# A change to a kernel

A Trainium2 kernel in raw Bass. Each change is traced through the code before it is run; then its result is given, and at the end why.

## The inputs

From the reference program:

~~~python
kernel_name = 'mk_gnn_resnorm_d2_gnn_r32_b1bfe8'
~~~

The reference program's inputs, by name, type and shape:

~~~text
x: float32 [3125, 16]
src: int32 [100000]
dst: int32 [100000]
edge_attr_16: float32 [100000, 16]
L0_gnn_W_msg: float32 [16, 256]
L0_gnn_b_msg: float32 [256]
L0_gnn_W_attn: float32 [16, 256]
L0_gnn_b_attn: float32 [256]
L1_gnn_eps1: float32 []
L1_gnn_w1a: float32 [16, 16]
L1_gnn_b1a: float32 [16]
L1_gnn_w1b: float32 [16, 16]
L1_gnn_b1b: float32 [16]
L1_gnn_eps2: float32 []
L1_gnn_w2a: float32 [16, 16]
L1_gnn_b2a: float32 [16]
L1_gnn_w2b: float32 [16, 16]
L1_gnn_b2b: float32 [16]
~~~

## The kernel

This version passes the check below. Parts that the changes do not touch are left out, as marked.

~~~python
from contextlib import ExitStack
import concourse.bass as bass
from concourse import mybir
F32 = mybir.dt.float32
BF16 = mybir.dt.bfloat16
FP16 = mybir.dt.float16
I32 = mybir.dt.int32
ALU = mybir.AluOpType
ACT = mybir.ActivationFunctionType
AX = mybir.AxisListType
P = 128
N = 3125
E = 100000
F = 16
C = F * F
NT = -(-N // P)
NP = NT * P
G = 8
PAIRS = G // 2
GROUPS = (E + N * (G - 1)) // G
T = -(-GROUPS // (3 * P)) * 3
S = T * P
ROW = 132
H0 = 100
WORDS = ROW // 2
KROWS = 100
SR = 256
SROWS = -(-E // SR)
ENDS = 2 * T
WIN = 20
NW = NP // WIN
WG = 16
CW = WIN * NT
EU = 3
UNITS = -(-E // (EU * P))
RT = E // (EU * P) + NW
RC = -(-RT // P)
LOOPS = ((E // G) // (3 * P) + 1, T // 3)
BIG = 2.0 ** 100
FAR = 3.0e38
HBLK = G * P
NBLK = -(-E // HBLK)
HST = 5
HCH = 7
HPRE = 9
HSTEPS = 96
PREP = 8
PP = 125
PC = E // PP // PREP
EPS = 1e-5
EXACT = 256
BLOCKS = [(n0, min(512, NP - n0)) for n0 in range(0, NP, 512)]
NB = len(BLOCKS)
assert NBLK <= HSTEPS + 2 and HSTEPS <= 3 * LOOPS[0] and GROUPS <= S and PP * PC * PREP == E and NW % WG == 0 and NW * WIN == NP
def ge(eng, sema, value):
    if not isinstance(value, int) or value > 0:
        eng.wait_ge(sema, value)
def program(nc, x, src, dst, ef, w_msg, b_msg, w_att, b_att, gin, out):
    with ExitStack() as ctx:
        def sem(name):
            return ctx.enter_context(nc.semaphore(name))
        def sb(name, shape, dt, at=ctx):
            return at.enter_context(nc.sbuf_tensor(name, shape, dt))
        def dram(name, shape, dt):
            return nc.dram_tensor(name, shape, dt).ap()
# ... lines 66 to 75 left out
        ends_sums_d = dram("ends_sums_d", (T, 2, 2 * C), F32)
        node_sums = dram("node_sums", (NP, 2 * C), F32)
        fence_d = dram("fence_d", (2, S), BF16)
        full_d = dram("full_d", (NW, P, CW), F32)
        extra_d = dram("extra_d", (3 * F, NP), F32)
        quad = ctx.enter_context(nc.psum_tensor("quad", [P, 4, 512], F32))
        bank = [quad[:, i, :] for i in range(4)] + [ctx.enter_context(nc.psum_tensor(f"bank{i}", [P, 512], F32)) for i in range(4, 8)]
        turned = bank[4][:, :].bitcast(BF16)
        identf = sb("identf", [P, P], F32)
        identb = sb("identb", [P, P], BF16)
        iotaf = sb("iotaf", [P, P], F32)
        ones_row = sb("ones_row", [1, P], F32)
        w500 = sb("w500", [P, NW], F32)
        wst = sb("wst", [KROWS, 2 * C], BF16)
        counts = sb("counts", [1, 3], I32)
        minus_f = sb("minus_f", [P, P], F32)
        ends_no = sb("ends_no", [P, ENDS], F32)
        ends_fence = sb("ends_fence", [P, ENDS + 1], F32)
        ends_run = sb("ends_run", [P, ENDS], F32)
        ends_row = sb("ends_row", [1, ENDS], I32)
        ends_node = sb("ends_node", [T, 2], I32)
        ends_at = sb("ends_at", [T, 2], F32)
# ... lines 98 to 117 left out
        pads = sb("pads", [P, G * WORDS], F32, setup)
# ... lines 119 to 168 left out
        fence = sb("fence", [P, 2, S], BF16, levels)
# ... lines 170 to 174 left out
        level1 = ExitStack()
# ... lines 176 to 178 left out
        em = sb("em", [P, 3, G, F, 2, F], F32, level1)
        mx = sb("mx", [P, 2, F, F], F32, level1)
        gmax = sb("gmax", [P, 3, C], F32, level1)
        run_max = sb("run_max", [P, 3, 2, P], F32, level1)
        run_hot = sb("run_hot", [P, 3, P], F32, level1)
        spb = sb("spb", [P, 3, 2 * C], F32, level1)
        estc = sb("estc", [P, 3], I32, level1)
        nodec = sb("nodec", [P, 3], I32, level1)
        level1.close()
        level2 = ExitStack()
        ends_top = sb("ends_top", [P, 2, T, 2], F32, level2)
        ends_sums = sb("ends_sums", [T, 2, 2 * C], F32, level2)
        ends_hot = sb("ends_hot", [T, 2, ENDS], F32, level2)
        ends_out = sb("ends_out", [T, 2, 2 * C], F32, level2)
        acc = sb("acc", [P, NT, 2 * C], F32, level2)
# ... lines 194 to 205 left out
        left = sb("left", [P, CW], BF16, ginx)
# ... lines 207 to 253 left out
            "ln_var ln_sd x1_ready hot_ready hot_used "
            "win_ps win_ev gin_in xs_ready conv_ps conv_ev xt_ps xt_ev hid_ps hid_ev map2 lsm_e lsm_s lsm_l "
            "y_ready out_done zero_ready iters_bcast units_ready src_out left_made left_ready "
            "left_or left_out left_past any_ready any_turned flag_ready zeros_out left_in left_ps left_kept "
            "sums_out extra_in agg_ready h_ready iotas_ready fetched").split()]
        (
            runs_ready, runs_turned, ends_ready, ends_out_d, ends_in, ends_rows, ends_rows_out, ends_rows_in, zeros_set, run_hot_ready, run_scanned,
            row_copied, ends_clear, scan_done, runs_subtracted, ends_kept, ends_sums_in, ends_less, ends_factor, ends_turned, ends_scaled, ends_added, ends_evicted, ends_set
        ) = [sem(n) for n in (
            "runs_ready runs_turned ends_ready ends_out_d ends_in ends_rows ends_rows_out ends_rows_in zeros_set run_hot_ready run_scanned "
            "row_copied ends_clear scan_done runs_subtracted ends_kept ends_sums_in ends_less ends_factor ends_turned ends_scaled ends_added ends_evicted ends_set").split()]
        node_in = [sem(f"node_in{i}") for i in range(5)]
        ends_spilled = [sem(f"ends_spilled{i}") for i in range(3)]
        ef_ld = [sem(f"ef_ld{i}") for i in range(2)]
        rows_out = [sem(f"rows_out{i}") for i in range(2)]
        blk_in = [sem(f"blk_in{i}") for i in range(3)]
        spill_out = [sem(f"spill_out{i}") for i in range(3)]
# ... lines 271 to 273 left out
        def blocks_by(t):
            return min(NBLK, HPRE + 89 * t // 96)
        def load_src(eng, c):
            n = min(HCH, E // HBLK - c * HCH)
            part = src[c * HCH * HBLK:(c * HCH + n) * HBLK].rearrange("(c p j) -> p c j", p=P, j=G)
            eng.dma_start(src_ring[:, c % 2, 0:n, :], part).then_inc(src_ld[c % 2], 16)
            if n < HCH:
                rest = E - (c * HCH + n) * HBLK
                eng.dma_start(src_ring[0:rest // G, c % 2, n, :], src[E - rest:E].rearrange("(p j) -> p j", j=G)).then_inc(src_ld[c % 2], 16)
        def sources(b, j, n):
            return blk_f[:, b, j:j + n, H0 // 2:WORDS]
        def scores(b, j, n):
            return em[:, b, j:j + n, :, 0, :].rearrange("p j i o -> p (j i) o")
        def messages(b, j, n):
            return em[:, b, j:j + n, :, 1, :].rearrange("p j i o -> p (j i) o")
        def loops(eng):
            return eng.value_load(counts[0:1, 0:1], min_val=LOOPS[0] - 3, max_val=LOOPS[1] - 3) + 3
        def dense_windows(eng):
            return eng.value_load(counts[0:1, 2:3], min_val=0, max_val=NW - 1) + 1
        def window_iters(engine, v):
            return nc.values_load_multi_w_load_instructions(win_iter[0:1, bass.ds(WG * v, WG + 1)], [engine], min_val=0,
                                                            max_val=RT)[1]
        block = ctx.enter_context(nc.Block())
        @block.sync
        def _(sp):
# ... lines 299 to 312 left out
            sp.dma_start(edge_rows[E:E + G, :].rearrange("(a e) r -> a (e r)", a=1),
                         pads[0:1, 0:G * WORDS]).then_inc(x_out, 16)
            def keep_h(n):
                sp.wait_ge(h_got[n % HST], 16 * G * (n // HST + 1))
                first, past = n * HBLK, min((n + 1) * HBLK, E)
                for c in range(first * PREP // E, (past - 1) * PREP // E + 1):
                    sp.wait_ge(rows_out[c % 2], 16 * (c // 2 + 1))
                with nc.allow_non_contiguous_dma(reason="the 16 numbers of a source at the end of each edge's row"):
                    sp.dma_start(edge_rows[first:past, H0 // 2:WORDS].rearrange("(p j) f -> p j f", j=G),
                                 h_stage[0:(past - first) // G, n % HST, :, :]).then_inc(h_out[n % HST], 16)
                if n % HCH == HCH - 1 and n // HCH + 2 < NBLK // HCH:
                    load_src(sp, n // HCH + 2)
# ... lines 325 to 341 left out
            sp.dma_start(gt[:, :, :], group_table.rearrange("(t p) k -> t p k", p=P)).then_inc(table_in, 16)
            sp.wait_ge(fence_ready, 1)
            sp.dma_start(fence_d.rearrange("a (t p) -> t a p", p=P), fence_r[:, :, :]).then_inc(fence_out, 16)
            sp.wait_ge(ends_ready, 1)
            sp.dma_start(ends_owner_d.rearrange("(t a) -> t a", a=2), ends_pair[:, :]).then_inc(ends_out_d, 16)
            sp.wait_ge(fence_out, 16)
            sp.dma_start(fence[:, :, :].rearrange("p a s -> p (a s)"),
                         fence_d.rearrange("(b a) s -> b (a s)", b=1).to_broadcast([P, 2 * S])).then_inc(fence_in, 16)
            sp.wait_ge(ends_out_d, 16)
            sp.dma_start(ends_own[:, :], ends_owner_d.rearrange("(a p) -> a p", a=1).to_broadcast([P, ENDS])).then_inc(ends_in, 16)
            sp.dma_start(ends_sums_d.rearrange("t a c -> t (a c)")[:, 0:C * 2], pads[0:T, 0:2 * C]).then_inc(zeros_set, 16)
            sp.dma_start(ends_sums_d.rearrange("t a c -> t (a c)")[:, C * 2:C * 4], pads[0:T, 0:2 * C]).then_inc(zeros_set, 16)
            sp.dma_start(node_sums.rearrange("(t p) c -> p t c", p=P), pads[:, 0:2 * C].unsqueeze(1).to_broadcast([P, NT, 2 * C])).then_inc(zeros_set, 16)
            for n in range(5, 6):
                keep_h(n)
            sp.wait_ge(ends_rows, 1)
            sp.dma_start(ends_run_d.rearrange("(a p) -> a p", a=1), ends_run[0:1, :]).then_inc(ends_rows_out, 16)
            sp.dma_start(ends_node_d.rearrange("(a p) -> a p", a=1), ends_row[0:1, :]).then_inc(ends_rows_out, 16)
            sp.wait_ge(ends_rows_out, 32)
            sp.dma_start(ends_at[:, :], ends_run_d.rearrange("(t a) -> t a", a=2)).then_inc(ends_rows_in, 16)
            with nc.allow_non_contiguous_dma(reason="the node of each row of the joined ends"):
                sp.dma_start(ends_node[:, :], ends_node_d.rearrange("(m p) -> p m", m=2)).then_inc(ends_rows_in, 16)
            def spill(t, b):
                sp.wait_ge(sums_kept, t + 1)
                for a, row in enumerate((0, P - 1)):
                    sp.dma_start(ends_sums_d[bass.ds(t, 1), a, :], spb[row:row + 1, b, :]).then_inc(ends_spilled[b], 16)
            for n in range(6, HPRE):
                keep_h(n)
            sp.dma_start(x_sb[:, 0:NT - 1, :], x[0:(NT - 1) * P, :].rearrange("(t p) f -> p t f", p=P)).then_inc(in_x, 16)
            sp.dma_start(x_sb[0:N - (NT - 1) * P, NT - 1, :], x[(NT - 1) * P:N, :]).then_inc(in_x, 16)
            sp.wait_ge(zeros_set, 48)
            for t in range(HSTEPS):
                for n in range(blocks_by(t), blocks_by(t + 1)):
                    keep_h(n)
                if t >= 3:
                    spill(t - 3, t % 3)
            n3 = loops(sp)
            with sp.Fori(HSTEPS // 3 - 1, n3) as i:
                for b in range(3):
                    spill(3 * i + b, b)
            for b in range(3):
                sp.wait_ge(ends_spilled[b], 32 * n3)
            sp.wait_ge(fetched, 1)
            sp.dma_start(ends_sums[:, :, :], ends_sums_d[:, :, :]).then_inc(ends_sums_in, 16)
            for b in range(3):
                sp.wait_ge(spill_out[b], 16 * n3)
            sp.wait_ge(ends_set, 32)
            nodes = node_sums.rearrange("(t p) c -> p t c", p=P)
            for k in range(5):
                sp.dma_start(acc[:, 5 * k:5 * k + 5, :], nodes[:, 5 * k:5 * k + 5, :]).then_inc(node_in[k], 16)
            sp.wait_ge(x1_ready, 1)
            for c in range(2):
# ... lines 394 to 400 left out
                sp.dma_start(gb[F:F + 1, c, :], bb.rearrange("(a f) -> a f", a=1)).then_inc(gin_in, 16)
                sp.dma_start(geps[:, c:c + 1], eps.rearrange("(a f) -> a f", a=1).to_broadcast([F, 1])).then_inc(gin_in, 16)
            hw = dense_windows(sp)
            with sp.Fori(0, hw) as w:
# ... lines 405 to 431 left out
        def _(pool):
            done = [0]
            def link(ins):
                done[0] += 1
                ins.then_inc(pool_step, 1)
                pool.wait_ge(pool_step, done[0])
            def iota(t, pattern, channel=0):
                link(pool.iota(t, pattern, base=0, channel_multiplier=channel, allow_small_or_imprecise_dtypes=True))
# ... lines 440 to 445 left out
            iota(node_id[:, :], [[P, NT]], 1)
            iota(w500[:, :], [[CW, NW]])
            iota(win_no[:, :], [[1, NW + 1]])
            iota(ends_no[:, :], [[1, ENDS]])
            link(pool.memset(ends_fence[:, :], -FAR))
            link(pool.memset(x_sb[:, :, :], 0.0))
            for m, one in ((identf, 1.0), (identb, 1.0), (minus_f, -1.0)):
                link(pool.memset(m[:, :], 0.0))
                link(pool.affine_select(out=m[:, :], in_=m[:, :], compare_op=ALU.not_equal, fill=one, base=0,
                                        pattern=[[-1, P]], channel_multiplier=1))
            pool.sem_inc(const_ready, 4)
            pool.memset(rows[:, :, :, 96:99], 1.0).then_inc(pre_fill, 1)
            pool.memset(rows[:, :, :, 99:100], 0.0).then_inc(pre_fill, 1)
            def collect(n):
                k, c = n % HST, n // HCH
                if n % HCH == 0:
                    pool.wait_ge(src_ld[c % 2], 16 * (c // 2 + 1) if (c + 1) * HCH * HBLK <= E else 16 * (c // 2 + 2))
                ge(pool, h_out[k], 16 * (n // HST))
                for j in range(G):
                    pool.indirect_dma_start(h_stage[:, k, j, :], None, x,
                                            bass.IndirectOffsetOnAxis(ap=src_ring[:, c % 2, n % HCH, j:j + 1], axis=0)).then_inc(h_got[k], 16)
# ... lines 467 to 499 left out
            def fetch(t, b, index, past):
                ge(pool, rows_turned, t - 2)
                ge(pool, slot_scored, PAIRS * (t - 2))
                pool.nop(nofuse=True)
                pool.indirect_dma_start(blk_f[:, b, :, :].rearrange("p g r -> p (g r)"), None, edge_rows[0:past, :],
                                        bass.IndirectOffsetOnAxis(ap=index, axis=0)).then_inc(blk_in[b], 16)
            def fetch_early(t):
                if t < NBLK:
                    pool.wait_ge(h_out[t % HST], 16 * (t // HST + 1))
                fetch(t, t % 3, est_i[:, t:t + 1], HBLK * (t + 1) if t < NBLK - 1 else E + G)
            def fetch_late(t, b, i):
                pool.wait_ge(blk_in[b], 16 * i)
                pool.nop(nofuse=True)
                pool.tensor_copy(estc[:, b:b + 1], est_i[:, bass.ds(t, 1)]).then_inc(pool_step, 1)
                pool.wait_ge(pool_step, base + t - HSTEPS)
                pool.nop(nofuse=True)
                fetch(t, b, estc[:, b:b + 1], E + G)
            def scatter(t, b, index):
                pool.wait_ge(sums_kept, t + 1)
                pool.nop(nofuse=True)
                pool.indirect_dma_start(node_sums, bass.IndirectOffsetOnAxis(ap=index, axis=0), spb[:, b, :], None,
                                        bounds_check=NP - 1, oob_is_err=False).then_inc(spill_out[b], 16)
            def scatter_late(t, b, i):
                pool.wait_ge(spill_out[b], 16 * i)
                pool.nop(nofuse=True)
                pool.tensor_copy(nodec[:, b:b + 1], run_row[:, bass.ds(t, 1)]).then_inc(row_copied, 1)
                pool.wait_ge(row_copied, t + 5)
                pool.nop(nofuse=True)
                scatter(t, b, nodec[:, b:b + 1])
            fetch_early(0)
            pool.memset(ends_max[:, :, :, :], -BIG).then_inc(ends_clear, 1)
            pool.sem_inc(row_copied, HSTEPS)
            pool.wait_ge(zeros_set, 48)
            for t in range(HSTEPS):
                fetch_early(t + 1)
                for n in range(blocks_by(t), blocks_by(t + 1)):
                    collect(n)
                if t >= 4:
                    scatter(t - 4, (t - 4) % 3, run_row[:, t - 4:t - 3])
            n3 = loops(pool)
            pool.wait_ge(h_out[(NBLK - 1) % HST], 16 * ((NBLK - 1) // HST + 1))
            with pool.Fori(HSTEPS // 3, n3) as i:
                for b in range(3):
                    fetch_late(3 * i + b + 1, (b + 1) % 3, i if b < 2 else i + 1)
                    scatter_late(3 * i + b - 4, (b + 2) % 3, i - 2 if b == 0 else i - 1)
            for k in range(4):
                scatter_late(3 * n3 - 4 + k, (k + 2) % 3, n3 - 2 if k == 0 else n3 - 1)
            pool.wait_ge(blk_in[0], 16 * n3 + 16)
            pool.nop(nofuse=True)
            pool.sem_inc(fetched, 1)
            pool.wait_ge(ends_evicted, 2)
            for m in range(2):
                pool.indirect_dma_start(node_sums, bass.IndirectOffsetOnAxis(ap=ends_node[:, m:m + 1], axis=0), ends_out[:, m, :], None,
                                        bounds_check=NP - 1, oob_is_err=False).then_inc(ends_set, 16)
            pool.wait_ge(x1_ready, 1)
            pool.iota(iota_key[:, :], [[1, CW]], base=0, channel_multiplier=0, allow_small_or_imprecise_dtypes=True).then_inc(iotas_ready, 1)
            pool.iota(iota_lo[:, :], [[1, P]], base=0, channel_multiplier=0, allow_small_or_imprecise_dtypes=True).then_inc(iotas_ready, 1)
        @block.tensor
        def _(pe):
# ... lines 559 to 561 left out
            pe.wait_ge(start_ready, 1)
            pe.transpose(bank[1][0:NT, 0:P], start_nm[:, :], identf[:, :]).then_inc(start_turned, 1)
            pe.wait_ge(row_ready, 1)
            pe.matmul(bank[7][:, 0:NW + 1], ones_row[0:1, :], r_row[0:1, :], start=True, stop=True).then_inc(iters_bcast, 1)
            pe.wait_ge(nm_in, 64)
            for k in range(4):
                mm = pe.transpose(bank[2][:, k * NT:(k + 1) * NT], nm4[:, k, :], identf[0:NT, 0:NT])
            mm.then_inc(nm_turned, 1)
            pe.wait_ge(carry_ready, 1)
            pe.transpose(bank[3][0:4, 0:T], carry[:, :], identf[0:T, 0:T]).then_inc(carry_turned, 1)
# ... lines 572 to 582 left out
            for k in range(2):
                for q in range(EU):
                    for c in range(RC):
                        n = min(P, RT - c * P)
                        mm = pe.transpose(bank[((3, 4, 2), (0, 1, 7))[k][q]][:, c * P:c * P + n],
                                          er[0:n, k, c, q * P:(q + 1) * P].bitcast(F32), identf[0:n, 0:n])
            mm.then_inc(er_turned, 1)
            pe.wait_ge(tables_ready, 1)
            def turn(t, b):
                pe.wait_ge(flag_done, t + 1)
                ge(pe, eft_done, t)
                for j in range(G):
                    mm = pe.transpose(turned[0:KROWS, j * P:(j + 1) * P], blk[:, b, j, 0:KROWS], identb[:, :])
                mm.then_inc(rows_turned, 1)
            def message(t, b, j):
                if j == 0:
                    pe.wait_ge(eft_done, t + 1)
                if j % 2 == 0:
                    ge(pe, slot_scored, PAIRS * t + j // 2 - 1)
                mm = pe.matmul(bank[j % 4][:, :], eft[:, b, j, :], wst[:, :], start=True, stop=True)
                if j % 2 == 1:
                    mm.then_inc(slot_product, 1)
            def total(t, b, j):
                if j == 0:
                    ge(pe, sums_kept, t)
                if j % 4 == 0:
                    pe.wait_ge(weighed, 2 * t + j // 4 + 1)
                if j == 0:
                    pe.wait_ge(run_hot_ready, t + 1)
                mm = pe.matmul(bank[5][:, :], run_hot[:, b, :], em[:, b, j, :, :, :].rearrange("p i a o -> p (i a o)"),
                               start=(j == 0), stop=(j == G - 1))
                if j == G - 1:
                    mm.then_inc(sum_done, 1)
            def turn_max(t, b):
                pe.wait_ge(max_taken, 4 * t + 4)
                ge(pe, exp_done, PAIRS * t)
                for h in range(2):
                    mm = pe.transpose(bank[6][:, h * P:(h + 1) * P], gmax[:, b, h * P:(h + 1) * P], identf[:, :])
                mm.then_inc(max_turned, 1)
            def subtract(t, b, q):
                if q == 0:
                    pe.wait_ge(run_scanned, 4 * t + 4)
                if q >= 2:
                    pe.wait_ge(exp_done, PAIRS * t + q - 1)
                else:
                    ge(pe, exp_done, PAIRS * t + q - 1)
                to = bank[7 - q % 2]
                pe.matmul(to[:, :].rearrange("p (k o) -> p k o", o=F), identf[:, :], scores(b, 2 * q, 2), start=True, stop=False)
                for h in range(2):
                    mm = pe.matmul(to[:, :].rearrange("p (j h c) -> p j h c", j=2, h=2)[:, :, h, :], run_max[:, b, h, :],
                                   minus_f[:, :].unsqueeze(1).to_broadcast([P, 2, P]), start=False, stop=(h == 1))
                mm.then_inc(runs_subtracted, 1)
            def step(t, b, before=3, left=3):
                def totals(*slots):
                    for j in slots:
                        if before >= 2:
                            total(t - 2, (b + 1) % 3, j)
                def subtracts(*pairs):
                    for q in pairs:
                        if before >= 1:
                            subtract(t - 1, (b + 2) % 3, q)
                subtracts(0, 1)
                for j in (4, 5):
                    message(t, b, j)
                totals(4, 5)
                for j in (6, 7):
                    message(t, b, j)
                subtracts(2)
                totals(6, 7)
                subtracts(3)
                if left >= 2:
                    turn(t + 2, (b + 2) % 3)
                if left >= 1:
                    for j in (0, 1):
                        message(t + 1, (b + 1) % 3, j)
                turn_max(t, b)
                if left >= 1:
                    for j in (2, 3):
                        message(t + 1, (b + 1) % 3, j)
                if before >= 1:
                    for j in range(G // 2):
                        total(t - 1, (b + 2) % 3, j)
            for t in range(2):
                turn(t, t)
            for j in range(G // 2):
                message(0, 0, j)
            for t in range(3):
                step(t, t, t)
            n3 = loops(pe)
            with pe.Fori(1, n3 - 1) as i:
                for b in range(3):
                    step(3 * i + b, b)
            for b in range(3):
                step(3 * n3 - 3 + b, b, 3, 2 - b)
            for q in range(PAIRS):
                subtract(3 * n3 - 1, 2, q)
            for j in range(G // 2, G):
                total(3 * n3 - 2, 1, j)
            for j in range(G):
                total(3 * n3 - 1, 2, j)
            pe.wait_ge(ends_factor, 1)
            for a in range(2):
                for h in range(2):
                    mm = pe.transpose(bank[0][0:T, (2 * a + h) * P:(2 * a + h + 1) * P], ends_max[:, h, :, a], identf[:, :])
            mm.then_inc(ends_turned, 1)
            pe.wait_ge(ends_scaled, 2)
            for m in range(2):
                for a in range(2):
                    mm = pe.matmul(bank[1 + m][0:T, :], ends_hot[:, a, m * T:(m + 1) * T], ends_sums[:, a, :], start=(a == 0), stop=(a == 1))
                mm.then_inc(ends_added, 1)
            pe.wait_ge(zero_ready, 1)
            def windows(v):
                iters = window_iters(mybir.EngineType.PE, v)
                for b in range(WG):
# ... lines 697 to 701 left out
                    with pe.Fori(iters[b], iters[b + 1]) as r:
                        for q in range(EU):
                            pe.wait_ge(hot_ready, EU * r + q + 1)
                            pe.matmul(bank[b % 4][:, 0:CW], hot_lo[:, q, :], hot_key[:, q, :], start=False, stop=False).then_inc(hot_used, 1)
                    pe.matmul(bank[b % 4][:, 0:CW], zero_b[:, 0:P], zero_b[:, :], start=False, stop=True).then_inc(win_ps, 1)
            windows(0)
            with pe.Fori(1, NW // WG) as v:
                windows(v)
            pe.wait_ge(any_ready, 1)
            pe.transpose(bank[6][0:1, 0:P], left_p[:, :], identf[:, :]).then_inc(any_turned, 1)
            pe.wait_ge(flag_ready, 1)
            some = pe.value_load(flag[0:1, 0:1], min_val=0, max_val=1)
            def left_products(c):
                with pe.If(some == 1):
                    hw = dense_windows(pe)
                    with pe.Fori(0, hw) as w:
                        pe.wait_ge(left_made, hw * c + w + 1)
                        for h in range(NT):
                            mm = pe.matmul(bank[6][0:3 * F, 0:WIN], xs[:, h, :, :].rearrange("p a f -> p (a f)"),
                                           left[:, :].rearrange("p (n h) -> p h n", h=NT)[:, h, :], start=(h == 0), stop=(h == NT - 1))
                        mm.then_inc(left_ps, 1)
            pe.wait_ge(win_ev, NW)
            pe.wait_ge(gin_in, 16 * 16)
            def neighbours(c, q):
                k, (n0, n) = c * NB + q, BLOCKS[q]
                ge(pe, xt_ev, k - 1)
                for t in range(n0 // P, (n0 + n) // P):
                    mm = pe.transpose(bank[k % 2][0:F, t * P - n0:t * P - n0 + P], (x1, hn)[c][:, t, :], identf[:, :])
                mm.then_inc(xt_ps, 1)
                ge(pe, conv_ev, k - 1)
                for h in range(NT):
                    mm = pe.matmul(bank[2 + k % 2][0:3 * F, 0:n], xs[:, h, :, :].rearrange("p a f -> p (a f)"), cnt[:, h, n0:n0 + n],
                                   start=(h == 0), stop=(h == NT - 1))
                mm.then_inc(conv_ps, 1)
            def map_first(c, q):
                k, (n0, n) = c * NB + q, BLOCKS[q]
                pe.wait_ge(conv_ev, k + 1)
                pe.wait_ge(agg_ready, k + 1)
                pe.wait_ge(xt_ev, k + 1)
                ge(pe, hid_ev, k - 1)
                pe.matmul(bank[4 + k % 2][0:F, 0:n], gw[:, c, :], agg[:, k % 2, 0:n], start=True, stop=False)
                pe.matmul(bank[4 + k % 2][0:F, 0:n], gwe[:, c, :], xt[:, k % 2, 0:n], start=False, stop=True).then_inc(hid_ps, 1)
            def map_second(c, q):
                k, (n0, n) = c * NB + q, BLOCKS[q]
                pe.wait_ge(hid_ev, k + 1)
                for t in range(n0 // P, (n0 + n) // P):
                    mm = pe.matmul(bank[7][:, t * F:(t + 1) * F], ut[:, k % 2, t * P - n0:(t + 1) * P - n0], gb[:, c, :],
                                   start=True, stop=True)
                mm.then_inc(map2, 1)
# ... lines 751 to 761 left out
        def _(act):
# ... lines 763 to 769 left out
            def raise_rows(c):
# ... lines 771 to 773 left out
                act.activation(rows[:, b, :, 0:3 * F].rearrange("p e (k f) -> p e k f", k=3),
                               ef_in[:, b, :, :].unsqueeze(2).to_broadcast([PP, PC, 3, F]), ACT.Copy).then_inc(rows_high, 1)
                act.wait_ge(rows_resid, c + 1)
                act.activation(rows[:, b, :, 3 * F:5 * F].rearrange("p e (k f) -> p e k f", k=2),
                               resid[:, :, :].unsqueeze(2).to_broadcast([PP, PC, 2, F]), ACT.Copy).then_inc(rows_mid, 1)
                if c + 2 < PREP:
                    act.wait_ge(rows_high, c + 1)
# ... lines 781 to 799 left out
            def flags(t, b, i):
                act.wait_ge(blk_in[b], 16 * (i + 1))
                act.nop(nofuse=True)
                act.activation(blk[:, b, :, KROWS - 1], gate[:, bass.ds(t * G, G)], ACT.Relu).then_inc(flag_done, 1)
            def keep_turned(t, b):
                act.wait_ge(rows_turned, t + 1)
                ge(act, slot_product, PAIRS * (t - 2))
                act.activation(eft[:, b, :, :].rearrange("p g e -> p (g e)"), turned[0:KROWS, :], ACT.Copy).then_inc(eft_done, 1)
            def exps(t, b, *pairs):
                for q in pairs:
                    act.wait_ge(runs_subtracted, PAIRS * t + q + 1)
                    act.activation(scores(b, 2 * q, 2), bank[7 - q % 2][:, :].rearrange("p (k o) -> p k o", o=F), ACT.Exp).then_inc(exp_done, 1)
            def keep_ends(t, b):
                act.wait_ge(run_scanned, 4 * t + 4)
                act.nop(nofuse=True)
                act.activation(ends_max[:, :, bass.ds(t, 1), :], run_max[:, b, :, 0:P:P - 1].unsqueeze(2), ACT.Copy).then_inc(ends_kept, 1)
            def keep_sums(t, b, i):
                act.wait_ge(sum_done, t + 1)
                ge(act, spill_out[b], 16 * i)
                ge(act, ends_spilled[b], 32 * i)
                act.activation(spb[:, b, :], bank[5][:, :], ACT.Copy).then_inc(sums_kept, 1)
            def step(t, b, i, before=3, left=3):
                if before >= 1:
                    exps(t - 1, (b + 2) % 3, 0, 1)
                    keep_ends(t - 1, (b + 2) % 3)
                    exps(t - 1, (b + 2) % 3, 2)
                if before >= 2:
                    keep_sums(t - 2, (b + 1) % 3, i - 1 if b < 2 else i)
                if before >= 1:
                    exps(t - 1, (b + 2) % 3, 3)
                if left >= 2:
                    keep_turned(t + 2, (b + 2) % 3)
                if left >= 3:
                    flags(t + 3, b, i + 1)
            for t in range(3):
                flags(t, t, 0)
                if t < 2:
                    keep_turned(t, t)
            act.wait_ge(ends_clear, 1)
            for t in range(6):
                step(t, t % 3, t // 3, t)
            n3 = loops(act)
            with act.Fori(2, n3 - 1) as i:
                for b in range(3):
                    step(3 * i + b, b, i)
            for b in range(3):
                step(3 * n3 - 3 + b, b, n3 - 1, 3, 2 - b)
            exps(3 * n3 - 1, 2, 0, 1)
            keep_ends(3 * n3 - 1, 2)
            exps(3 * n3 - 1, 2, 2, 3)
            keep_sums(3 * n3 - 2, 1, n3 - 1)
            keep_sums(3 * n3 - 1, 2, n3 - 1)
            act.wait_ge(ends_less, 1)
            act.activation(ends_max[:, :, :, :], ends_max[:, :, :, :], ACT.Exp).then_inc(ends_factor, 1)
            for m in range(2):
                act.wait_ge(ends_added, m + 1)
                act.activation(ends_out[:, m, :], bank[1 + m][0:T, :], ACT.Copy).then_inc(ends_evicted, 1)
            act.wait_ge(ln_var, 1)
            act.activation(st2[:, :], st1[:, :], ACT.Sqrt).then_inc(ln_sd, 1)
# ... lines 859 to 898 left out
        def _(dve):
            done = [0]
            def link(ins):
                done[0] += 1
                ins.then_inc(dve_step, 1)
                dve.wait_ge(dve_step, done[0])
# ... lines 905 to 917 left out
            def split_rows(c):
                b = c % 2
                dve.wait_ge(rows_high, c + 1)
                ge(dve, rows_mid, c)
                ge(dve, rows_done, c)
                dve.tensor_tensor(resid[:, :, :], ef_in[:, b, :, :], rows[:, b, :, 0:F], ALU.subtract).then_inc(rows_resid, 1)
                dve.wait_ge(rows_mid, c + 1)
                dve.tensor_tensor(rows[:, b, :, 5 * F:6 * F], resid[:, :, :], rows[:, b, :, 3 * F:4 * F],
                                  ALU.subtract).then_inc(rows_done, 1)
# ... lines 927 to 1034 left out
            link(dve.scalar_tensor_tensor(out=ends_own[:, :], in0=ends_new[:, :], scalar=-2.0 * NP, in1=ends_own[:, :], op0=ALU.mult, op1=ALU.add))
            dve.tensor_scalar(ends_row[:, :], ends_own[0:1, :], 2.0 * NP, None, ALU.add).then_inc(ends_rows, 1)
            dve.wait_ge(er_in, 16 * RC * EU * 2)
            lows, keys = (er[:, k, :, :].bitcast(F32) for k in range(2))
# ... lines 1039 to 1044 left out
            dve.tensor_copy(lows, er[:, 0, :, :]).then_inc(er_ready, 1)
            dve.wait_ge(runs_turned, 1)
            link(dve.tensor_copy(run_col[:, :], bank[6][:, 0:T]))
            link(dve.tensor_scalar(run_row[:, :], bank[6][:, T:2 * T], 2.0 * NP, None, ALU.add))
# ... lines 1049 to 1061 left out
            def score(t, b, q):
                dve.wait_ge(slot_product, PAIRS * t + q + 1)
                dve.tensor_tensor(em[:, b, 2 * q:2 * q + 2, :, :, :].rearrange("p j i a o -> p j i (a o)"),
                                  quad[:, 2 * q % 4:2 * q % 4 + 2, :].rearrange("p j (i c) -> p j i c", i=F),
                                  sources(b, 2 * q, 2).unsqueeze(3).to_broadcast([P, 2, F, 2 * F]),
                                  ALU.mult).then_inc(slot_scored, 1)
            def weigh(t, b, q):
                dve.wait_ge(exp_done, PAIRS * t + 2 * q + 2)
                dve.tensor_tensor(messages(b, 4 * q, 4), messages(b, 4 * q, 4), scores(b, 4 * q, 4), ALU.mult).then_inc(weighed, 1)
            def raise_empty(t, b, i):
                dve.wait_ge(blk_in[b], 16 * (i + 1))
                dve.nop(nofuse=True)
                dve.tensor_tensor(sources(b, 0, G), sources(b, 0, G),
                                  gate[:, bass.ds(t * G, G)].unsqueeze(2).to_broadcast([P, G, F]), ALU.max).then_inc(h_ready, 1)
            def step(t, b, i, before=3):
                dve.wait_ge(h_ready, t + 1)
                ge(dve, sum_done, t - 2)
                for q in range(3):
                    score(t, b, q)
                halves = mx[:, :, :, :].rearrange("p j i o -> p (j i) o")
                dve.wait_ge(slot_scored, PAIRS * t + 2)
                dve.tensor_tensor(halves, scores(b, 0, 2), scores(b, 2, 2), ALU.max).then_inc(max_taken, 1)
                score(t, b, 3)
                for q in range(2):
                    dve.wait_ge(slot_scored, PAIRS * t + 3 + q)
                    dve.wait_ge(max_taken, 4 * t + q + 1)
                    dve.tensor_tensor(halves, halves, scores(b, 4 + 2 * q, 2), ALU.max).then_inc(max_taken, 1)
                dve.wait_ge(max_taken, 4 * t + 3)
                dve.tensor_tensor(gmax[:, b, :].rearrange("p (i o) -> p i o", i=F), mx[:, 0, :, :], mx[:, 1, :, :],
                                  ALU.max).then_inc(max_taken, 1)
                dve.nop(nofuse=True)
                dve.tensor_scalar(run_hot[:, b, :], iotaf[:, :], run_col[:, bass.ds(t, 1)], None, ALU.is_equal).then_inc(run_hot_ready, 1)
                if before >= 1:
                    for q in range(2):
                        weigh(t - 1, (b + 2) % 3, q)
                raise_empty(t + 1, (b + 1) % 3, i if b < 2 else i + 1)
                if isinstance(t, int) and t == 0:
                    dve.wait_ge(fence_in, 16)
                dve.wait_ge(max_turned, t + 1)
                for h in range(2):
                    dve.nop(nofuse=True)
                    dve.tensor_tensor_scan(run_max[:, b, h, :], fence[:, 0, bass.ds(t * P, P)], bank[6][:, h * P:(h + 1) * P], 0.0,
                                           ALU.add, ALU.max).then_inc(run_scanned, 1)
                for h in range(2):
                    dve.wait_ge(run_scanned, 4 * t + h + 1)
                    dve.nop(nofuse=True)
                    back = run_max[:, b, h, ::-1]
                    dve.tensor_tensor_scan(back, fence[:, 1, bass.ds(t * P, P)], back, 0.0, ALU.add, ALU.max).then_inc(run_scanned, 1)
            raise_empty(0, 0, 0)
            for t in range(3):
                step(t, t, 0, t)
            with dve.Fori(1, n3) as i:
                for b in range(3):
                    step(3 * i + b, b, i)
            for q in range(2):
                weigh(3 * n3 - 1, 2, q)
            dve.wait_ge(ends_rows_in, 32)
            dve.wait_ge(weighed, 6 * n3)
            dve.wait_ge(fetched, 1)
            dve.wait_ge(ends_kept, 3 * n3)
            for h in range(2):
                dve.tensor_tensor_scan(ends_top[:, h, :, :].rearrange("p t a -> p (t a)"), ends_fence[:, 0:ENDS],
                                       ends_max[:, h, :, :].rearrange("p t a -> p (t a)"), 0.0, ALU.add, ALU.max).then_inc(scan_done, 1)
            dve.wait_ge(scan_done, 2)
            for h in range(2):
                part = ends_top[:, h, :, :].rearrange("p t a -> p (t a)")[:, ::-1]
                dve.tensor_tensor_scan(part, ends_fence[:, ENDS:0:-1], part, 0.0, ALU.add, ALU.max).then_inc(scan_done, 1)
            dve.wait_ge(scan_done, 4)
            dve.tensor_tensor(ends_max[:, :, :, :], ends_max[:, :, :, :], ends_top[:, :, :, :], ALU.subtract).then_inc(ends_less, 1)
            for a in range(2):
                link(dve.tensor_scalar(ends_hot[:, a, :], ends_no[0:T, :], ends_at[:, a:a + 1], None, ALU.is_equal))
            dve.wait_ge(ends_sums_in, 16)
            dve.wait_ge(ends_turned, 1)
            for a in range(2):
                sums = ends_sums[:, a, :].rearrange("p (i a o) -> p i a o", i=F, a=2)
                dve.tensor_tensor(sums, sums, bank[0][0:T, 2 * a * P:(2 * a + 2) * P].rearrange("p (i o) -> p i o", i=F).unsqueeze(2)
                                  .to_broadcast([T, F, 2, F]), ALU.mult).then_inc(ends_scaled, 1)
            for k in range(5):
                dve.wait_ge(node_in[k], 16)
# ... lines 1141 to 1157 left out
            def layernorm(result, v, square, n, ready):
                link(dve.tensor_reduce(st1[:, :], v[:, :, :], AX.X, ALU.add))
                link(dve.tensor_scalar(st1[:, :], st1[:, :], 1.0 / F, None, ALU.mult))
                link(dve.tensor_tensor(v[:, :, :], v[:, :, :], st1[:, :].unsqueeze(2).to_broadcast([P, NT, F]), ALU.subtract))
                link(dve.tensor_tensor(square[:, :, :], v[:, :, :], v[:, :, :], ALU.mult))
                link(dve.tensor_reduce(st1[:, :], square[:, :, :], AX.X, ALU.add))
                link(dve.tensor_scalar(st1[:, :], st1[:, :], 1.0 / F, EPS, ALU.mult, ALU.add))
                dve.sem_inc(ln_var, 1)
                dve.wait_ge(ln_sd, n)
                link(dve.reciprocal(st2[:, :], st2[:, :]))
                link(dve.tensor_tensor(result[:, :, :], v[:, :, :], st2[:, :].unsqueeze(2).to_broadcast([P, NT, F]), ALU.mult))
                dve.sem_inc(ready, 1)
# ... lines 1170 to 1241 left out
def kernel(**inputs):
# ... lines 1243 to 1247 left out
    for name, value in inputs.items():
# ... lines 1249 to 1252 left out
        a[name] = nc.dram_tensor(f"in_{name}", v.shape, mybir.dt.from_np(v.dtype), kind="ExternalInput").ap()
    out = nc.dram_tensor("out_0", (N, F), F32, kind="ExternalOutput").ap()
# ... lines 1255 to 1260 left out
~~~

## The check

Each version is built for the chip and then run in the instruction-level simulator with its race detector on. The run must end, and the outputs must be finite and agree with the reference within bounds. A version can fail by a data race, a semaphore race, a deadlock, NaN or inf, wrong values, a read of memory that it has not written, or a refusal by the build. The simulator fills memory that was never written with NaN and refuses most reads of bytes that still belong to an earlier tile.

## Change 1, to the kernel above

~~~diff
--- before.py
+++ after.py
@@ -88,7 +88,6 @@
         w500 = sb("w500", [P, NW], F32)
         wst = sb("wst", [KROWS, 2 * C], BF16)
         counts = sb("counts", [1, 3], I32)
-        minus_f = sb("minus_f", [P, P], F32)
         ends_no = sb("ends_no", [P, ENDS], F32)
         ends_fence = sb("ends_fence", [P, ENDS + 1], F32)
         ends_run = sb("ends_run", [P, ENDS], F32)
@@ -184,6 +183,7 @@
         spb = sb("spb", [P, 3, 2 * C], F32, level1)
         estc = sb("estc", [P, 3], I32, level1)
         nodec = sb("nodec", [P, 3], I32, level1)
+        zeros = sb("zeros", [P, 2 * C], F32, level1)
         level1.close()
         level2 = ExitStack()
         ends_top = sb("ends_top", [P, 2, T, 2], F32, level2)
@@ -257,11 +257,11 @@
             "left_or left_out left_past any_ready any_turned flag_ready zeros_out left_in left_ps left_kept "
             "sums_out extra_in agg_ready h_ready iotas_ready fetched").split()]
         (
-            runs_ready, runs_turned, ends_ready, ends_out_d, ends_in, ends_rows, ends_rows_out, ends_rows_in, zeros_set, run_hot_ready, run_scanned,
-            row_copied, ends_clear, scan_done, runs_subtracted, ends_kept, ends_sums_in, ends_less, ends_factor, ends_turned, ends_scaled, ends_added, ends_evicted, ends_set
+            runs_ready, runs_turned, ends_ready, ends_out_d, ends_in, ends_rows, ends_rows_out, ends_rows_in, zeros_ready, zeros_set, run_hot_ready, run_scanned,
+            row_copied, ends_clear, scan_done, runs_back, shifted, ends_kept, ends_sums_in, ends_less, ends_factor, ends_turned, ends_scaled, ends_added, ends_evicted, ends_set
         ) = [sem(n) for n in (
-            "runs_ready runs_turned ends_ready ends_out_d ends_in ends_rows ends_rows_out ends_rows_in zeros_set run_hot_ready run_scanned "
-            "row_copied ends_clear scan_done runs_subtracted ends_kept ends_sums_in ends_less ends_factor ends_turned ends_scaled ends_added ends_evicted ends_set").split()]
+            "runs_ready runs_turned ends_ready ends_out_d ends_in ends_rows ends_rows_out ends_rows_in zeros_ready zeros_set run_hot_ready run_scanned "
+            "row_copied ends_clear scan_done runs_back shifted ends_kept ends_sums_in ends_less ends_factor ends_turned ends_scaled ends_added ends_evicted ends_set").split()]
         node_in = [sem(f"node_in{i}") for i in range(5)]
         ends_spilled = [sem(f"ends_spilled{i}") for i in range(3)]
         ef_ld = [sem(f"ef_ld{i}") for i in range(2)]
@@ -345,13 +345,10 @@
             sp.wait_ge(ends_ready, 1)
             sp.dma_start(ends_owner_d.rearrange("(t a) -> t a", a=2), ends_pair[:, :]).then_inc(ends_out_d, 16)
             sp.wait_ge(fence_out, 16)
-            sp.dma_start(fence[:, :, :].rearrange("p a s -> p (a s)"),
-                         fence_d.rearrange("(b a) s -> b (a s)", b=1).to_broadcast([P, 2 * S])).then_inc(fence_in, 16)
+            for s0, s1 in ((0, 4 * P), (4 * P, S)):
+                sp.dma_start(fence[:, :, s0:s1], fence_d[:, s0:s1].unsqueeze(0).to_broadcast([P, 2, s1 - s0])).then_inc(fence_in, 16)
             sp.wait_ge(ends_out_d, 16)
             sp.dma_start(ends_own[:, :], ends_owner_d.rearrange("(a p) -> a p", a=1).to_broadcast([P, ENDS])).then_inc(ends_in, 16)
-            sp.dma_start(ends_sums_d.rearrange("t a c -> t (a c)")[:, 0:C * 2], pads[0:T, 0:2 * C]).then_inc(zeros_set, 16)
-            sp.dma_start(ends_sums_d.rearrange("t a c -> t (a c)")[:, C * 2:C * 4], pads[0:T, 0:2 * C]).then_inc(zeros_set, 16)
-            sp.dma_start(node_sums.rearrange("(t p) c -> p t c", p=P), pads[:, 0:2 * C].unsqueeze(1).to_broadcast([P, NT, 2 * C])).then_inc(zeros_set, 16)
             for n in range(5, 6):
                 keep_h(n)
             sp.wait_ge(ends_rows, 1)
@@ -367,12 +364,17 @@
                     sp.dma_start(ends_sums_d[bass.ds(t, 1), a, :], spb[row:row + 1, b, :]).then_inc(ends_spilled[b], 16)
             for n in range(6, HPRE):
                 keep_h(n)
+            sp.wait_ge(zeros_ready, 1)
+            for k in range(2):
+                sp.dma_start(ends_sums_d[:, k, :], zeros[0:T, :]).then_inc(zeros_set, 16)
+            sp.dma_start(node_sums.rearrange("(t p) c -> p t c", p=P), zeros[:, :].unsqueeze(1).to_broadcast([P, NT, 2 * C])).then_inc(zeros_set, 16)
             sp.dma_start(x_sb[:, 0:NT - 1, :], x[0:(NT - 1) * P, :].rearrange("(t p) f -> p t f", p=P)).then_inc(in_x, 16)
             sp.dma_start(x_sb[0:N - (NT - 1) * P, NT - 1, :], x[(NT - 1) * P:N, :]).then_inc(in_x, 16)
-            sp.wait_ge(zeros_set, 48)
             for t in range(HSTEPS):
                 for n in range(blocks_by(t), blocks_by(t + 1)):
                     keep_h(n)
+                if t == 3:
+                    sp.wait_ge(zeros_set, 48)
                 if t >= 3:
                     spill(t - 3, t % 3)
             n3 = loops(sp)
@@ -449,7 +451,7 @@
             iota(ends_no[:, :], [[1, ENDS]])
             link(pool.memset(ends_fence[:, :], -FAR))
             link(pool.memset(x_sb[:, :, :], 0.0))
-            for m, one in ((identf, 1.0), (identb, 1.0), (minus_f, -1.0)):
+            for m, one in ((identf, 1.0), (identb, 1.0)):
                 link(pool.memset(m[:, :], 0.0))
                 link(pool.affine_select(out=m[:, :], in_=m[:, :], compare_op=ALU.not_equal, fill=one, base=0,
                                         pattern=[[-1, P]], channel_multiplier=1))
@@ -528,12 +530,14 @@
                 scatter(t, b, nodec[:, b:b + 1])
             fetch_early(0)
             pool.memset(ends_max[:, :, :, :], -BIG).then_inc(ends_clear, 1)
+            pool.memset(zeros[:, :], 0.0).then_inc(zeros_ready, 1)
             pool.sem_inc(row_copied, HSTEPS)
-            pool.wait_ge(zeros_set, 48)
             for t in range(HSTEPS):
                 fetch_early(t + 1)
                 for n in range(blocks_by(t), blocks_by(t + 1)):
                     collect(n)
+                if t == 4:
+                    pool.wait_ge(zeros_set, 48)
                 if t >= 4:
                     scatter(t - 4, (t - 4) % 3, run_row[:, t - 4:t - 3])
             n3 = loops(pool)
@@ -615,53 +619,36 @@
                     mm.then_inc(sum_done, 1)
             def turn_max(t, b):
                 pe.wait_ge(max_taken, 4 * t + 4)
-                ge(pe, exp_done, PAIRS * t)
+                ge(pe, run_scanned, 4 * t)
                 for h in range(2):
                     mm = pe.transpose(bank[6][:, h * P:(h + 1) * P], gmax[:, b, h * P:(h + 1) * P], identf[:, :])
                 mm.then_inc(max_turned, 1)
-            def subtract(t, b, q):
-                if q == 0:
-                    pe.wait_ge(run_scanned, 4 * t + 4)
-                if q >= 2:
-                    pe.wait_ge(exp_done, PAIRS * t + q - 1)
-                else:
-                    ge(pe, exp_done, PAIRS * t + q - 1)
-                to = bank[7 - q % 2]
-                pe.matmul(to[:, :].rearrange("p (k o) -> p k o", o=F), identf[:, :], scores(b, 2 * q, 2), start=True, stop=False)
+            def turn_back(t, b):
+                pe.wait_ge(run_scanned, 4 * t + 4)
+                ge(pe, shifted, 2 * t)
                 for h in range(2):
-                    mm = pe.matmul(to[:, :].rearrange("p (j h c) -> p j h c", j=2, h=2)[:, :, h, :], run_max[:, b, h, :],
-                                   minus_f[:, :].unsqueeze(1).to_broadcast([P, 2, P]), start=False, stop=(h == 1))
-                mm.then_inc(runs_subtracted, 1)
+                    mm = pe.transpose(bank[7][:, h * P:(h + 1) * P], run_max[:, b, h, :], identf[:, :])
+                mm.then_inc(runs_back, 1)
             def step(t, b, before=3, left=3):
                 def totals(*slots):
                     for j in slots:
                         if before >= 2:
                             total(t - 2, (b + 1) % 3, j)
-                def subtracts(*pairs):
-                    for q in pairs:
-                        if before >= 1:
-                            subtract(t - 1, (b + 2) % 3, q)
-                subtracts(0, 1)
+                totals(0)
                 for j in (4, 5):
                     message(t, b, j)
-                totals(4, 5)
+                totals(1, 2)
                 for j in (6, 7):
                     message(t, b, j)
-                subtracts(2)
+                totals(3, 4, 5)
+                turn_max(t, b)
                 totals(6, 7)
-                subtracts(3)
                 if left >= 2:
                     turn(t + 2, (b + 2) % 3)
                 if left >= 1:
-                    for j in (0, 1):
+                    for j in range(4):
                         message(t + 1, (b + 1) % 3, j)
-                turn_max(t, b)
-                if left >= 1:
-                    for j in (2, 3):
-                        message(t + 1, (b + 1) % 3, j)
-                if before >= 1:
-                    for j in range(G // 2):
-                        total(t - 1, (b + 2) % 3, j)
+                turn_back(t, b)
             for t in range(2):
                 turn(t, t)
             for j in range(G // 2):
@@ -674,12 +661,9 @@
                     step(3 * i + b, b)
             for b in range(3):
                 step(3 * n3 - 3 + b, b, 3, 2 - b)
-            for q in range(PAIRS):
-                subtract(3 * n3 - 1, 2, q)
-            for j in range(G // 2, G):
-                total(3 * n3 - 2, 1, j)
-            for j in range(G):
-                total(3 * n3 - 1, 2, j)
+            for b in (1, 2):
+                for j in range(G):
+                    total(3 * n3 - 3 + b, b, j)
             pe.wait_ge(ends_factor, 1)
             for a in range(2):
                 for h in range(2):
@@ -805,10 +789,10 @@
                 act.wait_ge(rows_turned, t + 1)
                 ge(act, slot_product, PAIRS * (t - 2))
                 act.activation(eft[:, b, :, :].rearrange("p g e -> p (g e)"), turned[0:KROWS, :], ACT.Copy).then_inc(eft_done, 1)
-            def exps(t, b, *pairs):
-                for q in pairs:
-                    act.wait_ge(runs_subtracted, PAIRS * t + q + 1)
-                    act.activation(scores(b, 2 * q, 2), bank[7 - q % 2][:, :].rearrange("p (k o) -> p k o", o=F), ACT.Exp).then_inc(exp_done, 1)
+            def exps(t, b):
+                for q in range(2):
+                    act.wait_ge(shifted, 2 * t + q + 1)
+                    act.activation(scores(b, 4 * q, 4), scores(b, 4 * q, 4), ACT.Exp).then_inc(exp_done, 1)
             def keep_ends(t, b):
                 act.wait_ge(run_scanned, 4 * t + 4)
                 act.nop(nofuse=True)
@@ -820,13 +804,10 @@
                 act.activation(spb[:, b, :], bank[5][:, :], ACT.Copy).then_inc(sums_kept, 1)
             def step(t, b, i, before=3, left=3):
                 if before >= 1:
-                    exps(t - 1, (b + 2) % 3, 0, 1)
+                    exps(t - 1, (b + 2) % 3)
                     keep_ends(t - 1, (b + 2) % 3)
-                    exps(t - 1, (b + 2) % 3, 2)
                 if before >= 2:
                     keep_sums(t - 2, (b + 1) % 3, i - 1 if b < 2 else i)
-                if before >= 1:
-                    exps(t - 1, (b + 2) % 3, 3)
                 if left >= 2:
                     keep_turned(t + 2, (b + 2) % 3)
                 if left >= 3:
@@ -844,9 +825,8 @@
                     step(3 * i + b, b, i)
             for b in range(3):
                 step(3 * n3 - 3 + b, b, n3 - 1, 3, 2 - b)
-            exps(3 * n3 - 1, 2, 0, 1)
+            exps(3 * n3 - 1, 2)
             keep_ends(3 * n3 - 1, 2)
-            exps(3 * n3 - 1, 2, 2, 3)
             keep_sums(3 * n3 - 2, 1, n3 - 1)
             keep_sums(3 * n3 - 1, 2, n3 - 1)
             act.wait_ge(ends_less, 1)
@@ -1066,7 +1046,7 @@
                                   sources(b, 2 * q, 2).unsqueeze(3).to_broadcast([P, 2, F, 2 * F]),
                                   ALU.mult).then_inc(slot_scored, 1)
             def weigh(t, b, q):
-                dve.wait_ge(exp_done, PAIRS * t + 2 * q + 2)
+                dve.wait_ge(exp_done, 2 * t + q + 1)
                 dve.tensor_tensor(messages(b, 4 * q, 4), messages(b, 4 * q, 4), scores(b, 4 * q, 4), ALU.mult).then_inc(weighed, 1)
             def raise_empty(t, b, i):
                 dve.wait_ge(blk_in[b], 16 * (i + 1))
@@ -1091,12 +1071,11 @@
                                   ALU.max).then_inc(max_taken, 1)
                 dve.nop(nofuse=True)
                 dve.tensor_scalar(run_hot[:, b, :], iotaf[:, :], run_col[:, bass.ds(t, 1)], None, ALU.is_equal).then_inc(run_hot_ready, 1)
+                raise_empty(t + 1, (b + 1) % 3, i if b < 2 else i + 1)
                 if before >= 1:
-                    for q in range(2):
-                        weigh(t - 1, (b + 2) % 3, q)
-                raise_empty(t + 1, (b + 1) % 3, i if b < 2 else i + 1)
-                if isinstance(t, int) and t == 0:
-                    dve.wait_ge(fence_in, 16)
+                    weigh(t - 1, (b + 2) % 3, 0)
+                if isinstance(t, int) and t in (0, 2):
+                    dve.wait_ge(fence_in, (1 + t // 2) * 16)
                 dve.wait_ge(max_turned, t + 1)
                 for h in range(2):
                     dve.nop(nofuse=True)
@@ -1107,6 +1086,13 @@
                     dve.nop(nofuse=True)
                     back = run_max[:, b, h, ::-1]
                     dve.tensor_tensor_scan(back, fence[:, 1, bass.ds(t * P, P)], back, 0.0, ALU.add, ALU.max).then_inc(run_scanned, 1)
+                if before >= 1:
+                    weigh(t - 1, (b + 2) % 3, 1)
+                dve.wait_ge(runs_back, t + 1)
+                for q in range(2):
+                    slots = em[:, b, 4 * q:4 * q + 4, :, 0, :]
+                    dve.tensor_tensor(slots, slots, bank[7][:, 0:C].rearrange("p (i o) -> p i o", i=F).unsqueeze(1)
+                                      .to_broadcast([P, 4, F, F]), ALU.subtract).then_inc(shifted, 1)
             raise_empty(0, 0, 0)
             for t in range(3):
                 step(t, t, 0, t)
~~~

### Trace

1. Hunks in order.
 - `minus_f` [P,P] is dropped, and `zeros` [P,512] F32 is added last in `level1`.
 - Semaphores: `runs_subtracted` goes; `zeros_ready`, `runs_back` and `shifted` come.
 - SP: the `fence` load becomes two DMAs (columns 0:512 and 512:S), both on `fence_in`. The zero stores move after `keep_h(8)` and read `zeros`. SP's wait for 48 moves to t == 3.
 - Pool: the `minus_f` build goes. `zeros` is cleared after `ends_max`. The wait for 48 moves to t == 4.
 - PE: `subtract` is replaced by `turn_back` into bank 7. `turn_max` waits on `run_scanned`. All totals run at a lag of two steps, and the tail changes.
 - ACT: `exps` runs in place on `em`, two instructions per step.
 - DVE: `weigh` counts change, its halves move around the scans, `fence_in` is waited as 16 at t = 0 and 32 at t = 2, and two subtracts read bank 7.

2. Names and arithmetic. Does anything still use `minus_f` or `runs_subtracted`? The printed uses are all removed. The old product `run_max[:, b, h, :]` against minus identity gave -run_max[c, p] at column h*128+c. `turn_back` puts run_max[c, p] at bank 7 column h*128+c, and DVE subtracts it from slots viewed [P,4,F,F]. Column i*16+o matches `bank[7][:, 0:C]` split by i. The numbers agree.

3. Legality of the new operands. The DVE subtract has three free dims on each operand, one input in PSUM, and an fp32 output in SBUF. `score` already has that form. Bank 7 receives 256 fp32 columns, within 2 KiB. For `exps`, `scores(b, 4*q, 4)` merges j (stride 512) with i (16 x 32 = 512), so it is one clean dim. These are legal.

4. Zeros ordering. Who writes `zeros` before its DMAs read? `pool.memset(zeros...).then_inc(zeros_ready, 1)`, and SP waits `zeros_ready` 1. `keep_h(6..8)` now precede those DMAs. Pool reaches the memset after `fetch_early(0)`, which needs only `h_out[0]` from `keep_h(0)`. `blocks_by(0)` is 9, so blocks up to 8 are collected in the omitted Pool lines before this point, and no cycle forms. `scatter(0)` comes at t = 4 behind `zeros_set` 48. `spill(0)` comes at t = 3 behind the same count. Both destinations are zeroed first.

5. Does `zeros` lie over setup data still in use? It is allocated at the end of `level1`, above `nodec`. What lies below or beside it depends on omitted allocation lines, so this stays unknown. Later reuse of its bytes comes long after SP's wait for 48.

6. Deadlock, first trips. t = 0: the prologue turns rows 0 and 1 and issues messages 0..3. PE `step(0)` issues 4..7, which need `slot_scored` 1 and 2. DVE scores, giving `max_taken` 4, and `turn_max(0)` runs. Then come `turn(2)`, messages 0..3 of t = 1 (`slot_scored` 3 and 4), and `turn_back(0)`, waiting `run_scanned` 4. DVE scans after `max_turned` 1, waits `runs_back` 1, and raises `shifted` to 2. ACT `step(1)` then does `exps(0)`, giving `exp_done` 1 and 2.
 DVE `step(1)`: `weigh(0, 0)` needs `exp_done` 1, then the scans, then `weigh(0, 1)` needs 2. Both are available from ACT `step(1)`.

7. Middle trip, t = 10. PE `total(8, 0)` needs `weighed` 17, from DVE `step(9)` before its scans. Slot 4 needs 18, from the same step after its scans. PE finished `turn_max(9)` and `turn_back(9)` in its own `step(9)`, so DVE can get there. `sums_kept` 8 comes from ACT `step(9)`, which waits `sum_done` 8, from PE `step(9)`. DVE `step(10)` asks for `sum_done` 8. `turn(12)` needs `flag_done` 13, from ACT `step(9)`. No cycle.

8. Last trips, with n3 loops. PE's last step totals 3*n3-3. The tail totals 3*n3-2 and 3*n3-1. `weigh(3*n3-1, q)` follows DVE's loop and uses `exp_done` up to 6*n3, and `weighed` ends at 6*n3. ACT's `exps(3*n3-1)` needs `shifted` 6*n3, given by DVE's last step. `keep_sums(3*n3-2)` frees bank 5 for the final total. It drains.

9. Bank reuse. Bank 6: `turn_max(t)` waits `run_scanned` 4t, so the scans of t-1 that read it are done. Bank 7: `turn_back(t)` waits `shifted` 2t, so both subtracts are done. Bank 5 still waits `sums_kept`. ACT no longer reads banks 6 and 7 in the loop. No two engines meet in a bank here.

10. In-place `em`. Are the scores finished before the subtract? The last `halves` max waits `slot_scored` 4t+4, and its completion is carried through `max_taken`, `max_turned`, `run_scanned` and `runs_back`. `em` slot b is rewritten at t+3 after `sum_done` t+1, the total of t. `run_max[b]` is rewritten at t+3 after `weigh(t+2, 0)` has waited for ACT's `exps(t+2)`, queued behind `keep_ends(t)` on ACT's FIFO; `turn_back(t)` was awaited by DVE. Closed, by the same order that the moved half of `weigh` preserves.

11. `fence_in`. SP runs `for s0, s1 in ((0, 4 * P), (4 * P, S))` and issues both DMAs on one queue, each `.then_inc(fence_in, 16)`, with no wait between them. DVE waits 16 at t = 0 and then reads `fence[:, 0, 0:128]`. Is 16 reached only by the first DMA? Each DMA spreads over 16 engines (outer dim 128), each posting +1 separately. The Trainium skill's DMA page says that with two DMAs in flight on one semaphore, later engine completions can fill the count before the earlier DMA has landed, and that issuing from one queue does not order completion. So 9 increments of the first and 7 of the second satisfy `wait_ge(fence_in, 16)`. No other wait separates them: nothing DVE does before t = 0 makes SP hold back the second DMA.
 By contrast `zeros_set` is awaited only at its full 48, and `node_in` has one semaphore for each of five back-to-back loads. The 32 at t = 2 is the full total and is sound. Columns 512 onward are first read at t = 4, so only the 16 is at fault.

12. Could timing hide it? SP issues both loads well before DVE reaches the scans, so values would probably be right in a run. The missing order between the increments and the wait of 16 remains on every schedule and belongs to a semaphore race.

13. Weighing. The pipeline rewrite closes on counts, banks and arithmetic. The placement of `zeros` is unknown but unproven as a fault. The partial wait on `fence_in` is a structural fault, met at DVE's first scan. The forecast is that the race detector reports a semaphore race there.

Verdict before the run: it fails with a semaphore race (chance of passing: 22 in 100).

### Result

The version passed the check. It also gave the right result on a Trainium2 chip.

## Why change 1 passed

A near version failed with a data race:

~~~text
RaceCondition: Single-core race (core 0)
WRITE(run_hot) without proper synchronization with prior op READ(pads) that updates zeros_set to 32, but this WRITE only waited on zeros_set >= 0. The prior op is SDMA packets on HWDGE queue of SP (qSPDynamicHW) engines 0,1,2,3,4,5,6,7,8,9,10,11,12,13,14 (#33 on engine 0).
Prior Instruction I-105 :  SP DMACopy out=[dt.float32@ends_sums_d_set+512:[[1024, 120], [1, 512]]] in=[dt.float32@pads_set:[[528, 120], [1, 512]]] queue=qSPDynamicHW mode=Copy oob_is_err=True cce_op=AluOpType.bypass single_packet=False ant_dge_precooked=True  update:S[zeros_set]+=16
[cut]
~~~

From that version to this one (the hunks that bear on the fault; one other is left out):

~~~diff
--- before.py
+++ after.py
@@ -184,4 +184,5 @@
         estc = sb("estc", [P, 3], I32, level1)
         nodec = sb("nodec", [P, 3], I32, level1)
+        zeros = sb("zeros", [P, 2 * C], F32, level1)
         level1.close()
         level2 = ExitStack()
@@ -349,7 +350,4 @@
             sp.wait_ge(ends_out_d, 16)
             sp.dma_start(ends_own[:, :], ends_owner_d.rearrange("(a p) -> a p", a=1).to_broadcast([P, ENDS])).then_inc(ends_in, 16)
-            sp.dma_start(ends_sums_d.rearrange("t a c -> t (a c)")[:, 0:C * 2], pads[0:T, 0:2 * C]).then_inc(zeros_set, 16)
-            sp.dma_start(ends_sums_d.rearrange("t a c -> t (a c)")[:, C * 2:C * 4], pads[0:T, 0:2 * C]).then_inc(zeros_set, 16)
-            sp.dma_start(node_sums.rearrange("(t p) c -> p t c", p=P), pads[:, 0:2 * C].unsqueeze(1).to_broadcast([P, NT, 2 * C])).then_inc(zeros_set, 16)
             for n in range(5, 6):
                 keep_h(n)
@@ -367,4 +365,8 @@
             for n in range(6, HPRE):
                 keep_h(n)
+            sp.wait_ge(zeros_ready, 1)
+            for k in range(2):
+                sp.dma_start(ends_sums_d[:, k, :], zeros[0:T, :]).then_inc(zeros_set, 16)
+            sp.dma_start(node_sums.rearrange("(t p) c -> p t c", p=P), zeros[:, :].unsqueeze(1).to_broadcast([P, NT, 2 * C])).then_inc(zeros_set, 16)
             sp.dma_start(x_sb[:, 0:NT - 1, :], x[0:(NT - 1) * P, :].rearrange("(t p) f -> p t f", p=P)).then_inc(in_x, 16)
             sp.dma_start(x_sb[0:N - (NT - 1) * P, NT - 1, :], x[(NT - 1) * P:N, :]).then_inc(in_x, 16)
@@ -529,4 +531,5 @@
             fetch_early(0)
             pool.memset(ends_max[:, :, :, :], -BIG).then_inc(ends_clear, 1)
+            pool.memset(zeros[:, :], 0.0).then_inc(zeros_ready, 1)
             pool.sem_inc(row_copied, HSTEPS)
             for t in range(HSTEPS):
~~~

The easiest place to break was the early reuse of memory. `pads` belongs to the `setup` stack. The near version's message reports `WRITE(run_hot)` against the SP DMA I-105, which still reads `pads` while filling `ends_sums_d`; the write had waited only on `zeros_set >= 0`. So `run_hot` overlies `pads`.

The kernel before the change was protected by Pool's `pool.wait_ge(zeros_set, 48)` ahead of `fetch_early(1)`. PE runs `turn(1, 1)` before any message, and that needs `flag_done` 2, hence `blk_in[1]`, hence that wait. DVE's first `run_hot` write therefore followed all three stores. Moving the wait to `t == 4` removes this chain.

This version keeps the late wait but changes the source: `zeros = sb("zeros", [P, 2 * C], F32, level1)`, allocated before `level1.close()` beside `run_hot`, so the two do not share bytes. `zeros_ready` orders the memset before the stores. Before later buffers reuse the space, SP and Pool have both waited for `zeros_set` 48, and DVE follows through `fetched`. The rule, that a compute engine must not overwrite a DMA's source without proper synchronization with that DMA, comes from the message.

The trace in hindsight. Step 11 is wrong where it says "No other wait separates them". After both `fence` loads SP issues `sp.dma_start(ends_own[:, :], ...)` on the same queue, and DVE reads `ends_own` in its setup, before `step(0)`; the wait on `ends_in` itself is not printed. All three DMAs have 128 as slowest dim, so likely k = 16. By the Trainium skill's DMA page each engine's increment lands after every earlier write of that engine, so a full `ends_in` covers both loads. The count of 16 alone proves little there, yet the data has landed. That chain is reasoned, not isolated by a run; the checker accepted the wait and the chip's result was right.

Step 12's "on every schedule" falls with it, and so do step 13's "structural fault" and its forecast of a semaphore race. Step 5 asked only about `zeros` and never what had protected `pads` before, which the removed `pool.wait_ge(zeros_set, 48)` and PE's `turn` order show.

To carry over. When a wait on DMA stores is moved later, find which buffers overlie the stores' source and whether their first writes reached the old wait through other engines. Before calling a partial count on a shared DMA semaphore a race, look for a later DMA on the same queue and engines whose full count the reader has already awaited.
